# A change to a kernel

A Trainium2 kernel in Tile for eight cores. Each change is traced through the code before it is run; then its result is given, and at the end why.

## The inputs

From the reference program:

~~~python
kernel_name = 'mk_decoder_preln_d1_seqx_r4_a7534c'
~~~

The reference program's inputs, by name, type and shape, before any split over the cores:

~~~text
x: bfloat16 [16, 256, 512]
ctx_2048: bfloat16 [16, 256, 512]
mask_Bx1x2048_fk1: bfloat16 [16, 1, 512]
L0_attn_w_q: bfloat16 [512, 2048]
L0_attn_w_kv: bfloat16 [512, 1024]
L0_attn_w_dense: bfloat16 [2048, 512]
L0_xattn_Wq: bfloat16 [256, 256]
L0_xattn_bq: bfloat16 [256]
L0_xattn_Wk: bfloat16 [256, 256]
L0_xattn_bk: bfloat16 [256]
L0_xattn_Wv: bfloat16 [256, 256]
L0_xattn_bv: bfloat16 [256]
L0_ffn_Wg: bfloat16 [8, 512]
L0_ffn_W1: bfloat16 [8, 256, 512]
L0_ffn_W2: bfloat16 [8, 512, 256]
L0_ffn_W3: bfloat16 [8, 256, 512]
L0_ffn_bias: bfloat16 [8]
~~~

## The kernel

This version passes the check below.

~~~python
import concourse.bass as bass
import concourse.tile as tile
from concourse import mybir
BF = mybir.dt.bfloat16
HF = mybir.dt.float16
F32 = mybir.dt.float32
ALU = mybir.AluOpType
ACT = mybir.ActivationFunctionType
AX = mybir.AxisListType
CORES = ("core_a", "core_b", "hbm")
def input_shard_spec():
    return {
        "x": (CORES, None, None),
        "ctx_2048": (CORES, None, None),
        "mask_Bx1x2048_fk1": (CORES, None, None),
        "L0_ffn_W1": (CORES, None, None),
        "L0_ffn_W2": (CORES, None, None),
        "L0_ffn_W3": (CORES, None, None),
    }
def kernel(tc, ins, outs):
    nc = tc.nc
    out = outs[0]
    with (
        tc.sbuf_pool(name="const", bufs=1) as cp,
        tc.sbuf_pool(name="wts", bufs=1) as wtp,
        tc.sbuf_pool(name="work", bufs=2) as wp,
        tc.sbuf_pool(name="work1", bufs=1) as w1,
        tc.sbuf_pool(name="ptp", bufs=6) as ptp,
        tc.tile_pool(name="ps", bufs=2, space=bass.MemoryType.PSUM) as pp,
        tc.tile_pool(name="pss", bufs=1, space=bass.MemoryType.PSUM) as sp,
    ):
        body(tc, nc, ins, out, cp, wtp, wp, w1, ptp, pp, sp)
def body(tc, nc, ins, out, cp, wtp, wp, w1, ptp, pp, sp):
    V, A, G, PE = nc.vector, nc.scalar, nc.gpsimd, nc.tensor
    def ps(shape, dt=F32, tag="b"):
        return pp.tile(shape, dt, name="ps_" + tag, tag=tag)
    def load(q, t, src, **kw):
        q.dma_start(out=t, in_=src, **kw)
    x_sb = cp.tile([128, 4, 512], BF, name="x_sb")
    xr = ins["x"].rearrange("b (t p) h -> p (b t) h", p=128)
    wkv = wtp.tile([128, 4, 1024], BF, name="wkv", offset=16384)
    wkvr = ins["L0_attn_w_kv"].rearrange("(k p) e -> p k e", p=128)
    wq = wtp.tile([128, 4, 2048], BF, name="wq", offset=0)
    wqr = ins["L0_attn_w_q"].rearrange("(k p) e -> p k e", p=128)
    wd = cp.tile([128, 16, 512], BF, name="wd")
    wdr = ins["L0_attn_w_dense"].rearrange("(k p) e -> p k e", p=128)
    w13 = w1.tile([128, 4, 512], BF, name="w13", tag="xf")
    w2n = w1.tile([128, 4, 256], BF, name="w2n", tag="hi")
    xw = cp.tile([128, 3, 2, 256], BF, name="xw")
    ctx = cp.tile([128, 4, 512], BF, name="ctx")
    bqk = cp.tile([128, 2, 2], BF, name="bqk")
    bv = cp.tile([128, 256], BF, name="bv")
    mk = cp.tile([128, 8], BF, name="mk")
    wg = cp.tile([8, 512], BF, name="wg")
    eb = cp.tile([128, 8], BF, name="eb")
    S, Q = nc.sync, nc.gpsimd
    load(S, x_sb[:, 0:2, :], xr[:, 0:2, :])
    load(nc.scalar, bqk[:, 0, :], ins["L0_xattn_bq"].rearrange("(m p) -> p m", p=128), allow_slow_non_contiguous=True)
    load(nc.scalar, bqk[:, 1, :], ins["L0_xattn_bk"].rearrange("(m p) -> p m", p=128), allow_slow_non_contiguous=True)
    load(nc.scalar, bv[:], ins["L0_xattn_bv"][None, :].broadcast_to([128, 256]))
    load(nc.scalar, mk[:], ins["mask_Bx1x2048_fk1"].rearrange("b o (t p) -> p (b o t)", p=128), allow_slow_non_contiguous=True)
    load(nc.scalar, wg[:], ins["L0_ffn_Wg"][:, :])
    load(nc.scalar, eb[:], ins["L0_ffn_bias"][None, :].broadcast_to([128, 8]))
    load(S, wkv[:, :, 0:512], wkvr[:, :, 0:512])
    load(S, wkv[:, :, 512:1024], wkvr[:, :, 512:1024])
    for i in range(4):
        load(S, wq[:, :, i * 512:(i + 1) * 512], wqr[:, :, i * 512:(i + 1) * 512])
    for i in range(2):
        load(S, wd[:, i * 8:(i + 1) * 8, :], wdr[:, i * 8:(i + 1) * 8, :])
    load(S, ctx[:], ins["ctx_2048"].rearrange("b (t p) h -> p (b t) h", p=128))
    for i, n in enumerate(["L0_xattn_Wk", "L0_xattn_Wq", "L0_xattn_Wv"]):
        load(S, xw[:, (1, 0, 2)[i]], ins[n].rearrange("(t p) c -> p t c", p=128))
    load(S, x_sb[:, 2:4, :], xr[:, 2:4, :])
    load(S, w13[:, 0:2, :], ins["L0_ffn_W1"].rearrange("e (t p) h -> p (e t) h", p=128))
    load(S, w13[:, 2:4, :], ins["L0_ffn_W3"].rearrange("e (t p) h -> p (e t) h", p=128))
    load(S, w2n[:], ins["L0_ffn_W2"].rearrange("e (t p) h -> p (e t) h", p=128))
    identb = cp.tile([128, 128], BF, name="identb")
    identh = cp.tile([128, 128], HF, name="identh")
    for t in (identb, identh):
        V.memset(t[:], 1.0)
        G.affine_select(out=t[:], in_=t[:], pattern=[[1, 128]], compare_op=ALU.is_equal, fill=0.0, base=0, channel_multiplier=-1)
    mhalf = cp.tile([128, 2], F32, name="mhalf")
    V.memset(mhalf[:], -0.5)
    wed = nc.dram_tensor("wed", [8, 128, 3072], BF)
    def expert_prep():
        mine = w1.tile([128, 3, 1024], BF, name="mine", tag="wbc")
        for j in range(2):
            for half in range(2):
                p = ps([128, 8, 128], BF)
                for i in range(4):
                    k, f = half * 2 + i // 2, i % 2
                    PE.transpose(p[:, i, :], w13[:, j * 2 + f, k * 128:(k + 1) * 128], identb[:])
                yield 0.3
                V.tensor_copy(mine[:, j, half * 512:(half + 1) * 512], p[:, 0:4, :].rearrange("p a b -> p (a b)"))
        p = ps([128, 8, 128], BF)
        for kf in range(2):
            for ht in range(4):
                PE.transpose(p[:, kf * 4 + ht, :], w2n[:, ht, kf * 128:(kf + 1) * 128], identb[:])
        V.tensor_copy(mine[:, 2, :], p[:].rearrange("p a b -> p (a b)"))
        with tc.collective(replica_groups=[list(range(8))], shared_outs=[wed[:]], sems=1) as cc:
            (recv,) = cc.sems
            n = cc.remote_dma_broadcast_einops(wed[:], mine[:].rearrange("p a f -> p (a f)"), remote_sem=recv, repeat="R p f -> S R p f")
            cc.wait_inc(recv, n, acquire=[wed[:]])
        yield 0.5
    def load_experts():
        we = []
        for e in range(8):
            if e < 4:
                t = cp.tile([128, 3, 1024], BF, name=f"we{e}")
            else:
                t = wtp.tile([128, 3, 1024], BF, name=f"we{e}", offset=(e - 4) * 6144)
            nc.sync.dma_start(out=t[:].rearrange("p a f -> p (a f)"), in_=wed[e])
            we.append(t)
        return we
    xwT = cp.tile([128, 3, 2, 256], BF, name="xwT")
    wgT = cp.tile([128, 4, 8], HF, name="wgT")
    xk = cp.tile([128, 2, 2, 2, 512], HF, name="xk")
    xv = cp.tile([128, 2, 4, 16, 17], BF, name="xv")
    bqkf = cp.tile([128, 2, 2], F32, name="bqkf")
    mkf = cp.tile([128, 8], F32, name="mkf")
    ebf = cp.tile([128, 8], F32, name="ebf")
    eo = cp.tile([128, 2], F32, name="eo")
    kb = cp.tile([128, 2, 2], F32, name="kb")
    def cross_prep():
        V.tensor_copy(bqkf[:], bqk[:])
        V.tensor_copy(mkf[:], mk[:])
        V.tensor_copy(ebf[:], eb[:])
        oddi = cp.tile([128, 2], mybir.dt.int32, name="oddi")
        G.iota(oddi[:], pattern=[[0, 2]], base=0, channel_multiplier=1)
        V.tensor_scalar(oddi[:], oddi[:], 16, None, op0=ALU.bitwise_and)
        V.tensor_scalar(eo[:, 1:2], oddi[:, 1:2], 1.0 / 16, None, op0=ALU.mult)
        V.tensor_scalar(eo[:, 0:1], oddi[:, 0:1], -1.0 / 16, 1.0, op0=ALU.mult, op1=ALU.add)
        for par in range(2):
            V.tensor_scalar(kb[:, :, par], bqkf[:, 1, :], eo[:, par:par + 1], None, op0=ALU.mult)
        for i in range(3):
            p = ps([128, 8, 128], BF)
            for kc in range(2):
                for ot in range(2):
                    PE.transpose(p[:, kc * 2 + ot, :], xw[:, i, ot, kc * 128:(kc + 1) * 128], identb[:])
            yield 0.3
            V.tensor_copy(xwT[:, i].rearrange("p a b -> p (a b)"), p[:, 0:4, :].rearrange("p a b -> p (a b)"))
        p = ps([128, 8, 128], BF)
        for k in range(4):
            PE.transpose(p[:, k, 0:8], wg[:, k * 128:(k + 1) * 128], identb[0:8, 0:8])
        V.tensor_copy(wgT[:], p[:, 0:4, 0:8])
    def cross_kv(b):
        V.memset(xv[:, b, :, :, 16:17], 1.0)
        for m in range(2):
            p = ps([128, 512])
            for kc in range(2):
                PE.matmul(p[:], xwT[:, 1, kc, m * 128:(m + 1) * 128], ctx[:, b * 2 + kc, :], start=kc == 0, stop=kc == 1)
            yield 0.5
            for par in range(2):
                V.tensor_scalar(xk[:, b, m, par, :], p[:], eo[:, par:par + 1], kb[:, m, par:par + 1], op0=ALU.mult, op1=ALU.add)
        for st in range(4):
            p = ps([128, 512])
            for kc in range(2):
                PE.matmul(p[:, 0:256], ctx[:, b * 2 + kc, st * 128:(st + 1) * 128], xwT[:, 2, kc, :], start=kc == 0, stop=kc == 1)
            yield 0.3
            V.tensor_tensor(xv[:, b, st, :, 0:16], p[:, 0:256].rearrange("p (h d) -> p h d", d=16), bv[:].rearrange("p (h d) -> p h d", d=16), op=ALU.add)
            G.tensor_scalar(xv[:, b, st], xv[:, b, st], mkf[:, b * 4 + st:b * 4 + st + 1], None, op0=ALU.mult)
    def layernorm(src, dst):
        st6 = wp.tile([128, 2, 6], F32, name="st6")
        mv = wp.tile([128, 2, 2], F32, name="mv")
        ve = wp.tile([128, 2], F32, name="ve")
        rstd = wp.tile([128, 2], F32, name="rstd")
        for t in range(2):
            V.bn_stats(st6[:, t, :], src[:, t, :])
            V.bn_aggr(mv[:, t, :], st6[:, t, :])
        V.tensor_scalar(ve[:], mv[:, :, 1], 1e-5, None, op0=ALU.add)
        G.tensor_tensor(rstd[:], ve[:], mhalf[:], op=ALU.pow)
        for t in range(2):
            V.tensor_scalar(dst[:, t, :], src[:, t, :], mv[:, t, 0:1], rstd[:, t:t + 1], op0=ALU.subtract, op1=ALU.mult)
        return mv, rstd
    def transpose_tokens(src, dst):
        p = ps([128, 8, 128], HF)
        for k in range(4):
            for t in range(2):
                PE.transpose(p[:, k * 2 + t, :], src[:, t, k * 128:(k + 1) * 128], identh[:])
        V.tensor_copy(dst.rearrange("p k t -> p (k t)"), p[:].rearrange("p a b -> p (a b)"))
    x1 = cp.tile([128, 4, 512], F32, name="x1")
    x2 = x1
    ob = x_sb
    sa_scale = 128.0 ** -0.5
    big = cp.tile([128, 8192], HF, name="big")
    def self_attn(b):
        xn = wp.tile([128, 2, 512], HF, name="xn")
        layernorm(x_sb[:, b * 2:b * 2 + 2, :], xn)
        xnT = wp.tile([128, 4, 256], HF, name="xnT")
        transpose_tokens(xn, xnT[:])
        kT = wp.tile([128, 4, 256], HF, name="kT")
        for g2 in range(2):
            p = ps([128, 2, 256], tag="a")
            for g in range(2):
                e = (g2 * 2 + g) * 128
                for k in range(4):
                    PE.matmul(p[:, g, :], wkv[:, k, e:e + 128], xnT[:, k, :], start=k == 0, stop=k == 3)
            yield 1.0
            V.tensor_copy(kT[:, g2 * 2:g2 * 2 + 2, :], p[:])
        v = wp.tile([128, 2, 4, 129], BF, name="v")
        V.memset(v[:, :, :, 128:129], 1.0)
        for t in range(2):
            p = ps([128, 512], tag="a")
            for k in range(4):
                PE.matmul(p[:], xnT[:, k, t * 128:(t + 1) * 128], wkv[:, k, 512:1024], start=k == 0, stop=k == 3)
            yield 1.0
            A.copy(v[:, t, :, 0:128], p[:].rearrange("p (g d) -> p g d", d=128))
        cn = big[:, 0:4096].rearrange("p (t h d) -> p t h d", t=2, h=16)
        for g in range(4):
            qT = wp.tile([128, 4, 256], HF, name="qT")
            for h2 in range(2):
                p = ps([128, 2, 256], tag="a")
                for h in range(2):
                    e = (g * 4 + h2 * 2 + h) * 128
                    for k in range(4):
                        PE.matmul(p[:, h, :], wq[:, k, e:e + 128], xnT[:, k, :], start=k == 0, stop=k == 3)
                yield 1.0
                (A.copy if h2 else V.tensor_copy)(qT[:, h2 * 2:h2 * 2 + 2, :], p[:])
            P0 = wp.tile([128, 4, 256], BF, name="P0")
            P1 = wp.tile([128, 4, 128], BF, name="P1")
            for h2 in range(2):
                p = ps([128, 2, 256])
                hs = slice(h2 * 2, h2 * 2 + 2)
                PE.matmul(p[:], kT[:, g, 0:128], qT[:, hs, :], start=True, stop=True)
                A.activation(P0[:, h2 * 2:h2 * 2 + 2, :], p[:], ACT.Exp, scale=sa_scale)
            p = ps([128, 4, 128])
            PE.matmul(p[:], kT[:, g, 128:256], qT[:, :, 128:256], start=True, stop=True)
            yield 0.9
            A.activation(P1[:], p[:], ACT.Exp, scale=sa_scale)
            G.affine_select(out=P0[:, :, 0:128], in_=P0[:, :, 0:128], pattern=[[0, 4], [1, 128]], compare_op=ALU.is_ge, fill=0.0, base=0, channel_multiplier=-1)
            G.affine_select(out=P1[:], in_=P1[:], pattern=[[0, 4], [1, 128]], compare_op=ALU.is_ge, fill=0.0, base=0, channel_multiplier=-1)
            for t in range(2):
                for h2 in range(2):
                    p = ps([128, 2, 129])
                    for h in range(2):
                        hh = h2 * 2 + h
                        PE.matmul(p[:, h, :], P0[:, hh, t * 128:(t + 1) * 128], v[:, 0, g, :], start=True, stop=t == 0)
                        if t == 1:
                            PE.matmul(p[:, h, :], P1[:, hh, :], v[:, 1, g, :], start=False, stop=True)
                    yield 0.25
                    ri = wp.tile([128, 2, 1], F32, name="ri")
                    V.reciprocal(ri[:], p[:, :, 128:129])
                    V.tensor_tensor(cn[:, t, g * 4 + h2 * 2:g * 4 + h2 * 2 + 2, :], p[:, :, 0:128], ri[:].broadcast_to([128, 2, 128]), op=ALU.mult)
        cT = big[:, 4096:8192].rearrange("p (t h d) -> p t h d", t=2, h=16)
        for t in range(2):
            for hf in range(2):
                p = ps([128, 8, 128], HF)
                for i in range(8):
                    PE.transpose(p[:, i, :], cn[:, t, hf * 8 + i, :], identh[:])
                yield 0.6
                V.tensor_copy(cT[:, t, hf * 8:hf * 8 + 8, :], p[:])
        for t in range(2):
            p = ps([128, 512], tag="a")
            for k in range(16):
                PE.matmul(p[:], cT[:, t, k, :], wd[:, k, :], start=k == 0, stop=k == 15)
                if k % 4 == 3:
                    yield 1.0
            V.tensor_tensor(x1[:, b * 2 + t, :], p[:], x_sb[:, b * 2 + t, :], op=ALU.add)
    def cross_attn(b):
        xn = wp.tile([128, 2, 512], HF, name="xn")
        layernorm(x1[:, b * 2:b * 2 + 2, :], xn)
        q = w1.tile([128, 2, 512], HF, name="q")
        for m in range(2):
            p = ps([128, 512])
            for kc in range(2):
                PE.matmul(p[:], xwT[:, 0, kc, m * 128:(m + 1) * 128], xn[:, kc, :], start=kc == 0, stop=kc == 1)
            yield 0.5
            V.tensor_scalar(q[:, m, :], p[:], bqkf[:, 0, m:m + 1], None, op0=ALU.add)
        on = w1.tile([128, 4, 16, 16], HF, name="on")
        for m in range(2):
            for par in range(2):
                PT = []
                for st in range(4):
                    s = sp.tile([128, 4, 512], F32, name="s")
                    for j in range(4):
                        r = slice(j * 32, j * 32 + 32)
                        PE.matmul(s[:, j, :], xk[r, b, m, par, st * 128:(st + 1) * 128], q[r, m, :], start=True, stop=True)
                    t = ptp.tile([128, 4, 512], BF, name="PT")
                    A.activation(t[:], s[:], ACT.Exp, scale=0.25)
                    PT.append(t)
                    yield 2.0
                p = ps([128, 4, 4, 17])
                for tt in range(4):
                    for j in range(4):
                        for st in range(4):
                            PE.matmul(p[:, tt, j, :], PT[st][:, j, tt * 128:(tt + 1) * 128], xv[:, b, st, m * 8 + j * 2 + par, :], start=st == 0, stop=st == 3)
                    yield 0.4
                ri = wp.tile([128, 4, 4, 1], F32, name="rix")
                V.reciprocal(ri[:], p[:, :, :, 16:17])
                V.tensor_tensor(ri[:], ri[:], mkf[:, b * 4:b * 4 + 4, None, None].broadcast_to([128, 4, 4, 1]), op=ALU.mult)
                for tt in range(4):
                    ov = on[:, tt].rearrange("p (m j r) d -> p m j r d", m=2, j=4)[:, m, :, par, :]
                    V.tensor_tensor(ov, p[:, tt, :, 0:16], ri[:, tt].broadcast_to([128, 4, 16]), op=ALU.mult)
        for ot in range(2):
            p = ps([128, 4, 128], HF)
            for tt in range(4):
                PE.transpose(p[:, tt, :], on[:, tt, ot * 8:ot * 8 + 8, :].rearrange("p h d -> p (h d)"), identh[:])
            yield 0.3
            V.tensor_tensor(x2[:, b * 2 + ot, :], p[:].rearrange("p a b -> p (a b)"), x1[:, b * 2 + ot, :], op=ALU.add)
    def moe(b):
        xf = w1.tile([128, 2, 512], F32, name="xf")
        layernorm(x2[:, b * 2:b * 2 + 2, :], xf)
        hi = w1.tile([128, 2, 512], HF, name="hi")
        lo = w1.tile([128, 2, 512], HF, name="lo")
        A.copy(hi[:], xf[:])
        V.tensor_tensor(lo[:], xf[:], hi[:], op=ALU.subtract)
        hiT = w1.tile([128, 4, 256], HF, name="hiT")
        loT = w1.tile([128, 4, 256], HF, name="loT")
        transpose_tokens(hi, hiT[:])
        transpose_tokens(lo, loT[:])
        yield 1.0
        p = ps([128, 2, 8])
        for t in range(2):
            for i, src in enumerate((hiT, loT)):
                for k in range(4):
                    PE.matmul(p[:, t, :], src[:, k, t * 128:(t + 1) * 128], wgT[:, k, :], start=i == 0 and k == 0, stop=i == 1 and k == 3)
        yield 0.4
        r = wp.tile([128, 2, 8], F32, name="r")
        A.activation(r[:], p[:], ACT.Exp, scale=-1.0)
        V.tensor_scalar(r[:], r[:], 1.0, None, op0=ALU.add)
        V.reciprocal(r[:], r[:])
        sc = wp.tile([128, 2, 8], F32, name="sc")
        V.tensor_tensor(sc[:], r[:], ebf[:, None, :].broadcast_to([128, 2, 8]), op=ALU.add)
        mx = wp.tile([128, 2, 8], F32, name="mx")
        wsel = wp.tile([128, 2, 8], F32, name="wsel")
        den = wp.tile([128, 2], F32, name="den")
        for t in range(2):
            V.max(mx[:, t, :], sc[:, t, :])
            V.scalar_tensor_tensor(wsel[:, t, :], sc[:, t, :], mx[:, t, 1:2], r[:, t, :], op0=ALU.is_ge, op1=ALU.mult)
        V.reduce_sum(den[:], wsel[:], axis=AX.X)
        V.tensor_scalar(den[:], den[:], 2.0, None, op0=ALU.mult)
        V.reciprocal(den[:], den[:])
        wh = wp.tile([128, 2, 8], HF, name="wh")
        V.tensor_tensor(wh[:], wsel[:], den[:, :, None].broadcast_to([128, 2, 8]), op=ALU.mult)
        wbc = w1.tile([128, 8, 256], BF, name="wbc")
        for e2 in range(4):
            p = ps([128, 2, 256])
            for e in range(2):
                for t in range(2):
                    PE.matmul(p[:, e, t * 128:(t + 1) * 128], wh[:, t, e2 * 2 + e:e2 * 2 + e + 1].broadcast_to([128, 128]), identh[:], start=True, stop=True)
            yield 0.3
            A.copy(wbc[:, e2 * 2:e2 * 2 + 2, :], p[:])
        acc = [ps([128, 512], tag="a") for t in range(2)]
        for e in range(8):
            g = wp.tile([128, 2, 256], BF, name="g")
            for f in range(2):
                p = ps([128, 2, 256])
                for j in range(2):
                    for k in range(4):
                        c = k * 256 + f * 128
                        PE.matmul(p[:, j, :], we[e][:, j, c:c + 128], hiT[:, k, :], start=k == 0, stop=k == 3)
                yield 1.1
                th = wp.tile([128, 256], F32, name="th")
                A.activation(th[:], p[:, 0, :], ACT.Tanh, scale=0.5)
                u = wp.tile([128, 256], F32, name="u")
                V.scalar_tensor_tensor(u[:], th[:], 1.0, p[:, 0, :], op0=ALU.add, op1=ALU.mult)
                V.tensor_tensor(g[:, f, :], u[:], p[:, 1, :], op=ALU.mult)
            gw = wp.tile([128, 2, 256], BF, name="gw")
            V.tensor_tensor(gw[:], g[:], wbc[:, e:e + 1, :].broadcast_to([128, 2, 256]), op=ALU.mult)
            for t in range(2):
                for f in range(2):
                    PE.matmul(acc[t][:], gw[:, f, t * 128:(t + 1) * 128], we[e][:, 2, f * 512:(f + 1) * 512], start=e == 0 and f == 0, stop=e == 7 and f == 1)
            yield 1.0
        for t in range(2):
            V.tensor_tensor(ob[:, b * 2 + t, :], acc[t][:], x2[:, b * 2 + t, :], op=ALU.add)
    def drain(*gens):
        live = [[0.0, i, g] for i, g in enumerate(gens)]
        while live:
            cur = min(live)
            try:
                cur[0] += next(cur[2])
            except StopIteration:
                live.remove(cur)
    def chain(*gens):
        for g in gens:
            yield from g
    outr = out.rearrange("(r b) (t p) h -> p r (b t) h", r=8, p=128)
    drain(chain(self_attn(0), cross_prep(), cross_kv(0)))
    drain(cross_attn(0), chain(expert_prep(), self_attn(1), cross_kv(1)))
    we = load_experts()
    drain(cross_attn(1), moe(0))
    drain(moe(1))
    big_b = big[:].bitcast(BF)
    st = [wd[:].rearrange("p a f -> p (a f)").rearrange("p (r f) -> p r f", r=8), big_b.rearrange("p (r f) -> p r f", r=8)]
    with tc.collective(replica_groups=[list(range(8))], shared_outs=[wd[:], big_b], sems=2) as cc:
        for b in range(2):
            n = cc.remote_dma_broadcast_einops(st[b], ob[:, b * 2:b * 2 + 2, :].rearrange("p a f -> p (a f)"), remote_sem=cc.sems[b], repeat="R p f -> S p R f")
        for b in range(2):
            cc.wait_inc(cc.sems[b], n, acquire=[(wd[:], big_b)[b]])
            for t in range(2):
                (nc.sync, nc.scalar)[t].dma_start(out=outr[:, :, b * 2 + t, :], in_=st[b].rearrange("p r (t f) -> p r t f", t=2)[:, :, t, :])
~~~

## The check

Each version is built for the chip and then run in the instruction-level simulator with its race detector on. The run must end, and the outputs must be finite and agree with the reference within bounds. A version can fail by a data race, a semaphore race, a deadlock, NaN or inf, wrong values, a read of memory that it has not written, or a refusal by the build. The simulator fills memory that was never written with NaN and refuses most reads of bytes that still belong to an earlier tile. Tile gives a tile its slot at its first write; tiles of one tag take their slots in the order in which the code first writes them, while other ready work may be reordered; a deadlock over slots is found when the kernel is built.

## Change 1, to the kernel above

~~~diff
--- before.py
+++ after.py
@@ -26,14 +26,15 @@
         tc.sbuf_pool(name="work", bufs=2) as wp,
         tc.sbuf_pool(name="work1", bufs=1) as w1,
         tc.sbuf_pool(name="ptp", bufs=6) as ptp,
-        tc.tile_pool(name="ps", bufs=2, space=bass.MemoryType.PSUM) as pp,
+        tc.tile_pool(name="ps", bufs=3, space=bass.MemoryType.PSUM) as pp,
+        tc.tile_pool(name="psx", bufs=1, space=bass.MemoryType.PSUM) as xp,
         tc.tile_pool(name="pss", bufs=1, space=bass.MemoryType.PSUM) as sp,
     ):
-        body(tc, nc, ins, out, cp, wtp, wp, w1, ptp, pp, sp)
-def body(tc, nc, ins, out, cp, wtp, wp, w1, ptp, pp, sp):
+        body(tc, nc, ins, out, cp, wtp, wp, w1, ptp, pp, xp, sp)
+def body(tc, nc, ins, out, cp, wtp, wp, w1, ptp, pp, xp, sp):
     V, A, G, PE = nc.vector, nc.scalar, nc.gpsimd, nc.tensor
-    def ps(shape, dt=F32, tag="b"):
-        return pp.tile(shape, dt, name="ps_" + tag, tag=tag)
+    def ps(shape, dt=F32, tag="a"):
+        return (xp if tag == "x" else pp).tile(shape, dt, name="ps_" + tag, tag=tag)
     def load(q, t, src, **kw):
         q.dma_start(out=t, in_=src, **kw)
     x_sb = cp.tile([128, 4, 512], BF, name="x_sb")
@@ -83,7 +84,7 @@
     V.memset(mhalf[:], -0.5)
     wed = nc.dram_tensor("wed", [8, 128, 3072], BF)
     def expert_prep():
-        mine = w1.tile([128, 3, 1024], BF, name="mine", tag="wbc")
+        mine = w1.tile([128, 3, 1024], BF, name="mine", tag="mine")
         for j in range(2):
             for half in range(2):
                 p = ps([128, 8, 128], BF)
@@ -218,15 +219,24 @@
                 (A.copy if h2 else V.tensor_copy)(qT[:, h2 * 2:h2 * 2 + 2, :], p[:])
             P0 = wp.tile([128, 4, 256], BF, name="P0")
             P1 = wp.tile([128, 4, 128], BF, name="P1")
-            for h2 in range(2):
-                p = ps([128, 2, 256])
-                hs = slice(h2 * 2, h2 * 2 + 2)
-                PE.matmul(p[:], kT[:, g, 0:128], qT[:, hs, :], start=True, stop=True)
-                A.activation(P0[:, h2 * 2:h2 * 2 + 2, :], p[:], ACT.Exp, scale=sa_scale)
-            p = ps([128, 4, 128])
-            PE.matmul(p[:], kT[:, g, 128:256], qT[:, :, 128:256], start=True, stop=True)
-            yield 0.9
-            A.activation(P1[:], p[:], ACT.Exp, scale=sa_scale)
+            if b == 0:
+                s = sp.tile([128, 4, 512], F32, name="s")
+                for h2 in range(2):
+                    PE.matmul(s[:, h2, :], kT[:, g, 0:128], qT[:, h2 * 2:h2 * 2 + 2, :], start=True, stop=True)
+                PE.matmul(s[:, 2, :], kT[:, g, 128:256], qT[:, :, 128:256], start=True, stop=True)
+                yield 0.8
+                A.activation(P0[:], s[:, 0:2, :], ACT.Exp, scale=sa_scale)
+                A.activation(P1[:], s[:, 2, :], ACT.Exp, scale=sa_scale)
+            else:
+                for h2 in range(2):
+                    p = ps([128, 2, 256])
+                    hs = slice(h2 * 2, h2 * 2 + 2)
+                    PE.matmul(p[:], kT[:, g, 0:128], qT[:, hs, :], start=True, stop=True)
+                    A.activation(P0[:, hs, :], p[:], ACT.Exp, scale=sa_scale)
+                p = ps([128, 4, 128])
+                PE.matmul(p[:], kT[:, g, 128:256], qT[:, :, 128:256], start=True, stop=True)
+                yield 0.8
+                A.activation(P1[:], p[:], ACT.Exp, scale=sa_scale)
             G.affine_select(out=P0[:, :, 0:128], in_=P0[:, :, 0:128], pattern=[[0, 4], [1, 128]], compare_op=ALU.is_ge, fill=0.0, base=0, channel_multiplier=-1)
             G.affine_select(out=P1[:], in_=P1[:], pattern=[[0, 4], [1, 128]], compare_op=ALU.is_ge, fill=0.0, base=0, channel_multiplier=-1)
             for t in range(2):
@@ -279,7 +289,7 @@
                     A.activation(t[:], s[:], ACT.Exp, scale=0.25)
                     PT.append(t)
                     yield 2.0
-                p = ps([128, 4, 4, 17])
+                p = ps([128, 4, 4, 17], tag="x")
                 for tt in range(4):
                     for j in range(4):
                         for st in range(4):
@@ -304,7 +314,7 @@
         lo = w1.tile([128, 2, 512], HF, name="lo")
         A.copy(hi[:], xf[:])
         V.tensor_tensor(lo[:], xf[:], hi[:], op=ALU.subtract)
-        hiT = w1.tile([128, 4, 256], HF, name="hiT")
+        hiT = wp.tile([128, 4, 256], HF, name="hiT")
         loT = w1.tile([128, 4, 256], HF, name="loT")
         transpose_tokens(hi, hiT[:])
         transpose_tokens(lo, loT[:])
@@ -332,7 +342,7 @@
         V.reciprocal(den[:], den[:])
         wh = wp.tile([128, 2, 8], HF, name="wh")
         V.tensor_tensor(wh[:], wsel[:], den[:, :, None].broadcast_to([128, 2, 8]), op=ALU.mult)
-        wbc = w1.tile([128, 8, 256], BF, name="wbc")
+        wbc = wp.tile([128, 8, 256], BF, name="wbc")
         for e2 in range(4):
             p = ps([128, 2, 256])
             for e in range(2):
@@ -340,52 +350,52 @@
                     PE.matmul(p[:, e, t * 128:(t + 1) * 128], wh[:, t, e2 * 2 + e:e2 * 2 + e + 1].broadcast_to([128, 128]), identh[:], start=True, stop=True)
             yield 0.3
             A.copy(wbc[:, e2 * 2:e2 * 2 + 2, :], p[:])
-        acc = [ps([128, 512], tag="a") for t in range(2)]
-        for e in range(8):
-            g = wp.tile([128, 2, 256], BF, name="g")
-            for f in range(2):
-                p = ps([128, 2, 256])
+        hs = sp.tile([128, 4, 512], F32, name="s") if b else None
+        for t in range(2):
+            acc = ps([128, 512])
+            tok = slice(t * 128, t * 128 + 128)
+            for e in range(8):
+                p = hs[:, e % 4, :].rearrange("p (j f t) -> p j f t", j=2, f=2) if b else ps([128, 2, 2, 128])[:]
                 for j in range(2):
-                    for k in range(4):
-                        c = k * 256 + f * 128
-                        PE.matmul(p[:, j, :], we[e][:, j, c:c + 128], hiT[:, k, :], start=k == 0, stop=k == 3)
+                    for f in range(2):
+                        for k in range(4):
+                            c = k * 256 + f * 128
+                            PE.matmul(p[:, j, f, :], we[e][:, j, c:c + 128], hiT[:, k, tok], start=k == 0, stop=k == 3)
                 yield 1.1
-                th = wp.tile([128, 256], F32, name="th")
-                A.activation(th[:], p[:, 0, :], ACT.Tanh, scale=0.5)
-                u = wp.tile([128, 256], F32, name="u")
-                V.scalar_tensor_tensor(u[:], th[:], 1.0, p[:, 0, :], op0=ALU.add, op1=ALU.mult)
-                V.tensor_tensor(g[:, f, :], u[:], p[:, 1, :], op=ALU.mult)
-            gw = wp.tile([128, 2, 256], BF, name="gw")
-            V.tensor_tensor(gw[:], g[:], wbc[:, e:e + 1, :].broadcast_to([128, 2, 256]), op=ALU.mult)
-            for t in range(2):
+                th = wp.tile([128, 2, 128], F32, name="th")
+                A.activation(th[:], p[:, 0], ACT.Tanh, scale=0.5)
+                u = wp.tile([128, 2, 128], F32, name="u")
+                V.scalar_tensor_tensor(u[:], th[:], 1.0, p[:, 0], op0=ALU.add, op1=ALU.mult)
+                g = wp.tile([128, 2, 128], BF, name="g")
+                V.tensor_tensor(g[:], u[:], p[:, 1], op=ALU.mult)
+                gw = wp.tile([128, 2, 128], BF, name="gw")
+                V.tensor_tensor(gw[:], g[:], wbc[:, e:e + 1, tok].broadcast_to([128, 2, 128]), op=ALU.mult)
                 for f in range(2):
-                    PE.matmul(acc[t][:], gw[:, f, t * 128:(t + 1) * 128], we[e][:, 2, f * 512:(f + 1) * 512], start=e == 0 and f == 0, stop=e == 7 and f == 1)
-            yield 1.0
-        for t in range(2):
-            V.tensor_tensor(ob[:, b * 2 + t, :], acc[t][:], x2[:, b * 2 + t, :], op=ALU.add)
-    def drain(*gens):
+                    PE.matmul(acc[:], gw[:, f, :], we[e][:, 2, f * 512:(f + 1) * 512], start=e == 0 and f == 0, stop=e == 7 and f == 1)
+                yield 0.5
+            V.tensor_tensor(ob[:, b * 2 + t, :], acc[:], x2[:, b * 2 + t, :], op=ALU.add)
+            send(b, t)
+    outr = out.rearrange("(r b) (t p) h -> p r (b t) h", r=8, p=128)
+    def send(b, t):
+        st = (wd[:].rearrange("p a f -> p (a f)"), big[:].bitcast(BF))[b][:, t * 4096:(t + 1) * 4096]
+        with tc.collective(replica_groups=[list(range(8))], shared_outs=[st], sems=1) as cc:
+            (recv,) = cc.sems
+            n = cc.remote_dma_broadcast_einops(st.rearrange("p (r f) -> p r f", r=8), ob[:, b * 2 + t, :], remote_sem=recv, repeat="R p f -> S p R f")
+            cc.wait_inc(recv, n, acquire=[st])
+        nc.sync.dma_start(out=outr[:, :, b * 2 + t, :], in_=st.rearrange("p (r f) -> p r f", r=8))
+    def drain(*gens, rate=(1.0, 1.0)):
         live = [[0.0, i, g] for i, g in enumerate(gens)]
         while live:
             cur = min(live)
             try:
-                cur[0] += next(cur[2])
+                cur[0] += next(cur[2]) / rate[cur[1]]
             except StopIteration:
                 live.remove(cur)
     def chain(*gens):
         for g in gens:
             yield from g
-    outr = out.rearrange("(r b) (t p) h -> p r (b t) h", r=8, p=128)
+    we = []
     drain(chain(self_attn(0), cross_prep(), cross_kv(0)))
     drain(cross_attn(0), chain(expert_prep(), self_attn(1), cross_kv(1)))
-    we = load_experts()
-    drain(cross_attn(1), moe(0))
-    drain(moe(1))
-    big_b = big[:].bitcast(BF)
-    st = [wd[:].rearrange("p a f -> p (a f)").rearrange("p (r f) -> p r f", r=8), big_b.rearrange("p (r f) -> p r f", r=8)]
-    with tc.collective(replica_groups=[list(range(8))], shared_outs=[wd[:], big_b], sems=2) as cc:
-        for b in range(2):
-            n = cc.remote_dma_broadcast_einops(st[b], ob[:, b * 2:b * 2 + 2, :].rearrange("p a f -> p (a f)"), remote_sem=cc.sems[b], repeat="R p f -> S p R f")
-        for b in range(2):
-            cc.wait_inc(cc.sems[b], n, acquire=[(wd[:], big_b)[b]])
-            for t in range(2):
-                (nc.sync, nc.scalar)[t].dma_start(out=outr[:, :, b * 2 + t, :], in_=st[b].rearrange("p r (t f) -> p r t f", t=2)[:, :, t, :])
+    we.extend(load_experts())
+    drain(moe(0), chain(cross_attn(1), moe(1)), rate=(1.0, 1.15))
~~~

### Trace

1. The hunks in order.
- Pools: `ps` goes from 2 to 3 buffers, a one-buffer PSUM pool `psx` is added, and the default tag changes from "b" to "a".
- `expert_prep`: `mine` gets its own tag in `work1`.
- `self_attn`: for b == 0 the scores go to one `s` tile (banks 0-2 of four); for b == 1 they stay in `ps`.
- `cross_attn`: the value product takes tag "x".
- `moe`: `hiT` and `wbc` move to the two-buffer pool. The token half t becomes the outer loop with one `acc` per half. For b == 1 the hidden products use `hs`, an `s` tile. `send(b, t)` is called per half.
- `send`: four collectives, one semaphore each, staged in halves of `wd` and `big`.
- `drain`: gains a rate. `we` becomes a list filled later. moe(0) now runs beside cross_attn(1) followed by moe(1).

2. PSUM space. Tag "a" takes 3 banks, since its largest tile is [128,512] fp32 = 2 KiB. Tag "x" is 4·4·17·4 = 1088 B, one bank. `s` is 4·512·4 = 8 KiB, four banks. The sum is 3+1+4 = 8, exactly the eight banks the Trainium skill gives per partition. No tile asks for tag "b" any more.

3. SBUF space, in bytes per partition, small tiles rounded to 32.
- const: x_sb 4096, wd 16384, xw 3072, ctx 4096, bv 512, wg 1024, identities 512, we0-3 24576, xwT 3072, wgT 64, xk 8192, xv 4352, x1 8192, big 16384, ten small tiles 320. Sum 94848.
- wts: the offsets end at 24576.
- work, one buffer: xn, xnT, kT, qT, P0 and hiT 12288; v 2080; P1 1024; wbc 4096; th and u 2048; g and gw 1024; st6, mv, ve, rstd 160; ri and rix 96; r, sc, mx, wsel 256; den and wh 64. Sum 23136, doubled 46272.
- work1: xf 4096, hi, lo, loT, q and on 10240, mine 6144. Sum 20480.
- ptp: 6·4096 = 24576.
The total is 210752. The Trainium skill puts the usable space at about 208 KiB, so about 2,000 B remain. It fits, narrowly.

4. Can tag "a" with three slots deadlock now that an accumulator, hidden tiles and the other generator share it? Count tiles live in code order. moe(0) at e=0: `p` is written, then read by `th`, `u` and `g`, then `acc` takes its slot at its first matmul. At e=1, `acc` and `p` are live across `yield 1.1`: two. The other generator holds one more at any yield: a q, transpose, router or `wbc` tile in its preambles, or its own `acc` in moe(1), whose hidden products use `hs`. The maximum is 3. At the end of t=0 `acc` is read by the `ob` add before the t=1 `p` is written. A rotating `p` is released by ScalarE and VectorE reads that need no later "a" tile, so the first-write order can be served. No cycle.

5. In the second drain, self_attn(1) holds a dense `p` across `k % 4 == 3` yields, and cross_attn(0) holds one "a" tile; score tiles are read at once or after one yield. That is two live, and the count closes.

6. Does the single `s` slot have two users at once? self_attn(0) ends before cross_attn(0) starts. self_attn(1) takes the `else` arm. cross_attn(1) finishes in the chain before moe(1) writes `hs`, while moe(0) has `hs = None`. Users follow one another.

7. `hs` slices: e=0 uses bank 0, e=3 bank 3, e=4 bank 0 again, and the second half starts at bank 0. Reuse of bank 0 at e=4 must follow the reads of e=0 by `th`, `u` and `g`; the tile's dependency tracking supplies that. Within one bank the four (j, f) groups run one after another, each opening with `start=k == 0`. By the Trainium skill's PSUM page first_mm clears the bank's bits but not data, so finished quarters survive.

8. Accumulation: `acc` sees e=0,f=0 with start, then 15 more matmuls without it, to e=7,f=1. Other matmuls between them hit other banks. Each group has one opener in its own bank.

9. Values: `p[:, j, f, :]` holds features f for 128 tokens; `gw[:, f, :]` is [128,128] and multiplies `we[e][:, 2, f*512:...]`. `wbc[:, e:e+1, tok]` picks the same tokens. With e=7, t=1, tok = 128..255, matching `hiT[:, k, tok]`. The arithmetic is that of the old loop, halved. `u` and `g` each have one PSUM input, which is legal.

10. `hiT` and `wbc` live through all of moe(0) while moe(1) writes its own; two slots suffice. `xf`, `hi`, `lo` and `loT` have one slot but end in the preamble, before the long loops.

11. self_attn(0) shapes: `s[:, h2, :]` is [128,512] against a moving [128,2,256]; bank 2 takes [128,4,128]; `A.activation(P0[:], s[:, 0:2, :], ...)` has output [4,256] and input [2,512]. Counts match, 512, 512 and 1024, and flat order agrees: head h sits at bank h//2, column (h%2)·256, and P1 maps as 4·128. Would the builder demand equal dims? No printed line or page states such a check, so it remains a risk only. Bank 3 is never read.

12. `send`: for b=0 `st` is a 4096-column half of `wd`, whose last readers are the dense matmuls of self_attn(1), finished in code order. For b=1 it is half of `big`, likewise done. Could a faster peer write into `wd` while this core still reads it? `shared_outs=[st]` declares exactly the bytes written, as the final collective declared whole buffers. The shape is 8·512 = 4096, and `outr[:, :, b*2+t, :]` is p r 512.

13. Semaphores: each send has one, waited with its own `n`, then the copy out. Whether successive collectives reuse a number is decided in lines not printed. All cores run the same order, and each send here is a broadcast among all eight cores, waited with its own `n`, so waits likely do not cross in this kernel.

14. `ob[:, b*2+t]` overwrites `x_sb`, whose last readers were the self-attention adds. `we` is filled before any `moe` body runs; `send` and `outr` are bound before the drains.

15. Forecast: no certain fault appears. The riskiest new access is the remote write into `wd` halves while peers may lag, closed by `shared_outs=[st]` with `acquire=[st]`. The reshaped activation in step 11 and the narrow SBUF margin leave a build refusal as the main remainder.

Verdict before the run: it passes the check (chance of passing: 75 in 100).

### Result

The version passed the check.

## Why change 1 passed

A near version deadlocked:

~~~text
concourse.bass_interp.DeadlockException: Deadlock detected!
Tile q_1327 (needed by I-1348, InstTensorScalarPtr from kernel.py::278) is waiting for a slot of tag 'q' (without tag= or offset=, a tile's tag is its name) of pool 'work1' (bufs=1); all of that tag's slots are held by q_622.
If the tiles on a line above must be live at the same time, raise bufs= for their tag or give some of them another tag.
Core 0, ins I-1371, InstMatmult from kernel.py::287 deadlocked waiting for instruction I-1348, InstTensorScalarPtr from kernel.py::278 to complete in instruction I-1371
[cut]
~~~

From that version to this one:

~~~diff
--- before.py
+++ after.py
@@ -85,5 +85,5 @@
     wed = nc.dram_tensor("wed", [8, 128, 3072], BF)
     def expert_prep():
-        mine = w1.tile([128, 3, 1024], BF, name="mine", tag="wbc")
+        mine = w1.tile([128, 3, 1024], BF, name="mine", tag="mine")
         for j in range(2):
             for half in range(2):
@@ -315,5 +315,5 @@
         A.copy(hi[:], xf[:])
         V.tensor_tensor(lo[:], xf[:], hi[:], op=ALU.subtract)
-        hiT = w1.tile([128, 4, 256], HF, name="hiT")
+        hiT = wp.tile([128, 4, 256], HF, name="hiT")
         loT = w1.tile([128, 4, 256], HF, name="loT")
         transpose_tokens(hi, hiT[:])
@@ -343,5 +343,5 @@
         wh = wp.tile([128, 2, 8], HF, name="wh")
         V.tensor_tensor(wh[:], wsel[:], den[:, :, None].broadcast_to([128, 2, 8]), op=ALU.mult)
-        wbc = w1.tile([128, 8, 256], BF, name="wbc")
+        wbc = wp.tile([128, 8, 256], BF, name="wbc")
         for e2 in range(4):
             p = ps([128, 2, 256])
@@ -395,10 +395,7 @@
         for g in gens:
             yield from g
-    outr = out.rearrange("(r b) (t p) h -> p r (b t) h", r=8, p=128)
-    def load_moe(b):
-        if b == 0:
-            we.extend(load_experts())
-        yield from moe(b)
     we = []
     drain(chain(self_attn(0), cross_prep(), cross_kv(0)))
-    drain(chain(cross_attn(0), load_moe(0)), chain(expert_prep(), self_attn(1), cross_kv(1), cross_attn(1), moe(1)), rate=(1.0, 1.2))
+    drain(cross_attn(0), chain(expert_prep(), self_attn(1), cross_kv(1)))
+    we.extend(load_experts())
+    drain(moe(0), chain(cross_attn(1), moe(1)), rate=(1.0, 1.15))
~~~

The easiest break was the one-slot tag `q` in `work1`: each `cross_attn` writes one `q` and reads it in all 16 `st` rounds. Two calls interleaved in code order would need two slots.

The printed drains prevent that. `drain(cross_attn(0), chain(expert_prep(), self_attn(1), cross_kv(1)))` runs to the end before `drain(moe(0), chain(cross_attn(1), moe(1)), rate=(1.0, 1.15))` starts, so every read of the first `q` is written before the second `q` is.

The near version put `cross_attn(1)` in the same drain as `cross_attn(0)`. By the yields, `cross_attn(0)` costs 40. The chain before `cross_attn(1)` costs 1.7 + 29.6 + 2.2 = 33.5, or about 27.9 at rate 1.2. So `cross_attn(1)` began with score products of `cross_attn(0)` still to come. The message says `q_1327` waits for the slot held by `q_622`, and I-1371 on the tensor engine waits for I-1348. Likely the remaining reads of `q_622` stand behind I-1371 because each first-writes a tile of the one-slot tag `s` later in code order than I-1371, which also writes an `s` tile. The rule, that first writes of a tag follow code order over its slots, comes from the statement of the check; the message shows only the wait for the slot.

PSUM tag "a" also holds: `acc` and `p` of `moe(0)` make two, and one tile of `cross_attn(1)` beside them would still fit the new `bufs=3`.

On a chip. No chip run of this version is shown, and a pass in the simulator leaves that open.

The trace in hindsight. The outcome was right, but the trace never tested `q`; step 6 asked for one user at a time ("Users follow one another") only of `s`, and did not name the boundary between the two `cross_attn` calls.

Step 10 is false: "live through all of moe(0) while moe(1) writes its own". `moe(0)` yields 2.6 + 16·1.6 = 28.2, while `cross_attn(1)` takes 40/1.15, about 34.8, so `moe(0)` ends before `moe(1)` begins. Step 4's "its own `acc` in moe(1)" fails likewise; three still stands, but only as an upper bound. Step 8's "Each group has one opener in its own bank" holds for `acc` but not for the hidden products: as step 7 says, four of those groups share a bank, one after another.

The byte total 210752 recounts. The pass settles step 11's reshaped activation and the space margin for this build. Steps 12 and 13 rested partly on collective lines not printed; the pass found no race there.

To carry over. When a change interleaves two generators through a cost-driven drain, sum the yields to see which calls overlap in code order, then check every one-buffer tag that both calls write, not only the PSUM ones.
